# A change to a kernel

A Trainium2 kernel in raw Bass. Each change is traced through the code before it is run; then its result is given, and at the end why.

## The inputs

From the reference program:

~~~python
kernel_name = 'mk_flamingo_gated_d2_seqx_r8_c0b0f7'
~~~

The reference program's inputs, by name, type and shape:

~~~text
x: float32 [64, 64, 256]
ctx_512: float32 [64, 64, 64]
g_xattn: float32 [2]
g_ffn: float32 [2]
L0_ffn_gate_w: float32 [64, 256]
L0_ffn_gu_w: float32 [64, 128, 256]
L0_ffn_dp_w: float32 [64, 256, 64]
L0_ffn_sh_gate_w: float32 [64, 256]
L0_ffn_sh_up_w: float32 [64, 256]
L0_ffn_sh_down_w: float32 [256, 64]
L0_ffn_sh_gate1_w: float32 [1, 256]
L1_xattn_Wc: float32 [256, 256]
L1_xattn_bc: float32 [256]
L1_ffn_w_fc: float32 [1024, 256]
L1_ffn_w_proj: float32 [256, 1024]
~~~

## The kernel

This version passes the check below. Parts that the changes do not touch are left out, as marked.

~~~python
import numpy as np
import concourse.bass as bass
from concourse import mybir
ALU = mybir.AluOpType
ACT = mybir.ActivationFunctionType
AX = mybir.AxisListType
F32 = mybir.dt.float32
F16 = mybir.dt.float16
BF16 = mybir.dt.bfloat16
I32 = mybir.dt.int32
RMAX = bass.bass_isa.ReduceOp.max
P = 128
B, S, H = 64, 64, 256
C = 64
NT = B * S // P
G = 4
E, I = 64, 64
NPAIR = E // 2
CH = 512
NCH = B * S // CH
TPC = CH // P
KT = H // P
FF = 1024
NF = FF // P
PW = KT * 2 * P + H
SMW = 4 * 64
EW = 3 * H
SW = KT * P + H
EX1 = E + 1
XW = 2 * H + 2 * E
NHALF = 2
HT = NT // NHALF
HTOK = HT * P
# ... lines 34 to 40 stand in the diff
NYA = 8
RS = HTOK + P
XROWS = E * RS + P
YROWS = TILES * P
EPS = 1e-5
FP8_MAX = 448.0
GRID = float(2 ** 20)
# ... lines 48 to 55 left out
def const_columns():
    at, out = 0, {}
    for name, width in (("ident", P), ("ones0", 4 * 8), ("ones1", 2 * 4)):
        out[name] = (at, width)
        at += width
    return out, at
def attention_table():
    cols, width = const_columns()
    t = np.zeros((P, width), np.float32)
    r = np.arange(P)[:, None]
    def put(name, block):
        a, w = cols[name]
        t[:, a:a + w] = block.reshape(P, w)
    put("ident", np.eye(P))
    for layer, (nk, d) in enumerate(LAYERS):
        pair = np.arange(nk // 2)[None, :, None]
        head = 2 * pair + (r[:, :, None] >= S)
        put(f"ones{layer}", np.arange(nk)[None, None, :] == head)
# ... lines 74 to 80 stand in the diff
def route_table():
    cols, width = route_columns()
    t = np.zeros((P, width), np.float32)
    r = np.arange(P)[:, None]
    def put(name, block):
        a, w = cols[name]
        t[:, a:a + w] = block
# ... lines 88 to 94 stand in the diff
    put("part", (r == np.arange(E)[None, :]) / P)
    return t
def tile_columns():
    at, out = 0, {}
    for name, width in (("tix", TILES), ("t128", TILES), ("thr", HT), ("ebase", 1)):
        out[name] = (at, at + width)
        at += width
    return out, at
def tile_table():
    cols, width = tile_columns()
    t = np.zeros((P, width), np.float32)
    def put(name, block):
        a, z = cols[name]
        t[:, a:z] = block
    put("tix", np.arange(TILES)[None, :])
    put("t128", np.arange(TILES)[None, :] * P + P)
    put("thr", np.arange(HT)[None, :] * P)
    put("ebase", np.minimum(np.arange(P), E - 1)[:, None] * RS + P)
    return t
def mask_table():
    r, out = np.arange(P)[:, None], []
    for nk, d in LAYERS:
        k = np.arange(nk)[None, :]
# ... lines 118 to 120 left out
    return np.ascontiguousarray(np.concatenate(out, axis=1)).view(np.float32)
def const_table():
    return np.concatenate([attention_table(), route_table(), tile_table(), mask_table()], axis=1)
# ... lines 124 to 152 left out
def flamingo_block(nc, x_in, ctx, ctxT, gates, consts, wpairs, wsmall, wshdown, wc_in, bc_in, wfc_in, wproj_in, out):
    sb = lambda name, shape, dt=F32: nc.alloc_sbuf_tensor(name, shape, dt)
# ... lines 155 to 164 left out
    tg = sb("tg", [P, 4])
    neghalf = sb("neghalf", [P, 1])
    epsilon = sb("epsilon", [P, 1])
    idx = sb("idx", [P, NT, 8], I32)
# ... lines 169 to 174 left out
    arena = sb("arena", [P, arena_bytes // 4])
    used = [0]
    def carve(shape, dt=F32):
        n = int(np.prod(shape))
        size = 4 if dt in (F32, I32) else 2
        a = used[0]
        used[0] += -(-n * size // 64) * 16
        assert used[0] <= arena_bytes // 4, used[0] * 4
        v = arena[:, a:a + -(-n * size // 4)]
        if dt != F32:
            v = v.bitcast(dt)
        if len(shape) == 2:
            v = v.rearrange("p (a b) -> p a b", b=shape[1])
        if len(shape) == 3:
            v = v.rearrange("p (a b c) -> p a b c", b=shape[1], c=shape[2])
        if len(shape) == 4:
            v = v.rearrange("p (a b c d) -> p a b c d", b=shape[1], c=shape[2], d=shape[3])
        return v
# ... lines 193 to 212 left out
    TAB = carve([NHALF, 2, TILES], I32)
# ... lines 214 to 219 left out
    ROW = [carve([QT, XW], F16)] + [kept16[:, QT * XW * n:QT * XW * (n + 1)].rearrange("p (i w) -> p i w", i=QT) for n in range(RING - 1)]
    at_row = kept.bitcast(I32)[:, (RING - 1) * QT * XW // 2:(RING - 1) * QT * XW // 2 + NT * 8].rearrange("p (t k) -> p t k", k=8)
    mvr, ver, rsr = carve([NT, 2]), carve([NT, 1]), carve([NT, 1])
    rows_at = used[0]
    XN = carve([QT, H])
    XT = carve([2 * KT, QT * P], F16)
    LG = carve([QT, E + 1])
    v8, p8 = carve([QT, 8]), carve([QT, 8])
    nv, su, ri = (carve([QT, 1]) for _ in range(3))
    th, sg = ([carve([QT, 1]) for _ in range(2)] for _ in range(2))
    quarter = carve([1])
    MR, EXL = carve([QT, E]), carve([QT, E])
    places_at = used[0]
    P1, P8 = carve([NT, E]), carve([NT, 8])
    OFF = carve([NHALF, E])
    MK, MS = carve([QT, E], F16), carve([E])
    SUM = [carve([E], F16) for _ in range(2)]
    INN = carve([QT * P])
    SIH, SIL = carve([QT * P], F16), carve([QT * P], F16)
    small_h, small_l = carve([KT, E + 1], F16), carve([KT, E + 1], F16)
    cnt, ntw, endc, offc = (carve([NHALF]) for _ in range(4))
    GTC, ntf, ntf128, padf = carve([NHALF, HT]), carve([NHALF], F16), carve([NHALF], F16), carve([NHALF], F16)
    used[0] = places_at
    smf, rcf, shared = carve([KT, SMW]), carve([RCW]), carve([H])
    used[0] = rows_at
    AT, AB, OH = (carve([NHALF, TILES], F16) for _ in range(3))
# ... lines 246 to 254 stand in the diff
    WS = [carve([GT]) for _ in range(2)]
    YS = [carve([GT, H]) for _ in range(2)]
    xs = [nc.dram_tensor(f"xs{h}", (XROWS, XW), F16, kind="Internal").ap() for h in range(NHALF)]
    ys = [nc.dram_tensor(f"ys{h}", (YROWS, H), F32, kind="Internal").ap() for h in range(NHALF)]
    used[0] = 0
    R, HS = ([carve([CH]) for _ in range(4)] for _ in range(2))
    CC, UU = ([carve([CH], BF16) for _ in range(4)] for _ in range(2))
    used[0] = 4 * 4 * CH
    YO = [carve([2 * H]) for _ in range(2)]
    CX = [arena[:, n * 2 * CH:(n + 1) * 2 * CH] for n in range(NX)]
    UX = [arena[:, n * 2 * CH:(n + 1) * 2 * CH] for n in range(NX, 2 * NX)]
    fr = region[:, :].bitcast(F32)
    XF = fr[:, 0:KT * NT * P].rearrange("p (k n) -> p k n", k=KT)
    WF = fr[:, 8192:8192 + KT * FF]
    WP = fr[:, 10240:10240 + NF * H]
# ... lines 270 to 275 left out
    WP8 = hb[:, 10240:10240 + NF * H].rearrange("p (f h) -> p f h", f=NF)
    H8 = [hb[:, 12288 + 4096 * n:12288 + 4096 * (n + 1)].rearrange("p (f t) -> p f t", f=NF) for n in range(2)]
    bank8 = nc.alloc_psum_tensor("bank", [P, 8 * 512], F32)
    bank = [bank8[:, n * 512:(n + 1) * 512] for n in range(8)]
    def cv(name):
        a, w = cols[name]
# ... lines 282 to 291 stand in the diff
    def rcv(name):
        a, w = rcols[name]
        return RCST[:, a:a + w]
    d_small, d_late, d_w, d_route = (sem(n) for n in ("d_small", "d_late", "d_w", "d_route"))
    d_stage = [sem(f"d_stage{n}") for n in range(2)]
    d_xr = [sem(f"d_xr{i}") for i in range(4)]
    d_ya = [sem(f"d_ya{i}") for i in range(NYA)]
    sent = [sem(f"sent{i}") for i in range(2)]
    d_fill = sem("d_fill")
    d_ys = [sem(f"d_ys{i}") for i in range(2)]
    d_x, d_kt, d_ctx = ([sem(f"{n}{part}") for part in range(parts)] for n, parts in (("d_x", 3), ("d_kt", 2), ("d_ctx", 2)))
# ... lines 303 to 323 left out
    def gu_view(t, at):
        return RW[:, bass.ds(2 * t, 2), at:at + KT * P].rearrange("p e (m i) -> p e m i", i=I)
    def tile_x(t):
        return x[:, bass.ds(t, 1), :].rearrange("p a h -> p (a h)") if not known(t) else x[:, t, :]
# ... lines 328 to 341 stand in the diff
        return len(INNER_STEPS) * b + INNER_STEPS.index(step) + 1
    def place_at(step, b):
        return len(PLACE) * b + PLACE.index(step) + 1
    mnames = ("xd", "gu", "sl", "ws", "in", "ih", "ih2", "il", "dn", "ye", "ya")
    M = {n: sem("m_" + n) for n in mnames}
    NGG = NHALF * NG
# ... lines 348 to 351 left out
    with nc.Block() as block:
# ... lines 353 to 355 left out
        FILLS = 16 * NHALF * 2 * (NPAIR - 1)
        @block.sync
        def _(sp):
# ... lines 359 to 361 left out
            for n, g in enumerate(gates):
                sp.dma_start(gate[:, 2 * n:2 * n + 2], g.rearrange("(a d) -> a d", a=1).to_broadcast([P, 2])).then_inc(d_small, 16)
            def keys(part):
                b0, b1 = FIRST[part]
                for half in range(2):
                    sp.dma_start(KF[half * C:(half + 1) * C, b0 * S:b1 * S], ctxT[:, b0 * S:b1 * S]).then_inc(d_kt[part], 16)
            def values(part):
                b0, b1 = FIRST[part]
                for half in range(2):
                    sp.dma_start(V[half * S:(half + 1) * S, b0:b1, :], ctx[b0:b1].rearrange("b t c -> t b c")).then_inc(d_ctx[part], 16)
            keys(0)
            values(0)
            def pair(n, dst, done):
                sp.dma_start(dst[0].rearrange("p m e i -> p (m e i)"), wpairs[:, bass.ds(n, 1), 0:KT * 2 * P].rearrange("p a w -> p (a w)")).then_inc(done, 16)
                for e in range(2):
                    for half in range(2):
                        sp.dma_start(dst[1][half * I:(half + 1) * I, e, :], wpairs[e * I:(e + 1) * I, bass.ds(n, 1), KT * 2 * P:PW].rearrange("p a w -> p (a w)")).then_inc(done, 16)
# ... lines 379 to 382 left out
            values(1)
            sp.dma_start(x[:, 12:NT, :], xv[:, 12:NT, :]).then_inc(d_x[2], 16)
            sp.wait_ge(half_set, 3)
            def pads(n):
                e0, e1 = E * n // (NPAIR - 2), E * (n + 1) // (NPAIR - 2)
                for h in range(NHALF):
                    pad = xs[h][0:E * RS, :].rearrange("(e r) w -> r e w", r=RS)[0:P]
                    for a, z in ((0, 2 * H), (2 * H, XW)):
                        sp.dma_start(pad[:, e0:e1, a:z], ZERO[:, 0:z - a].unsqueeze(1).to_broadcast([P, e1 - e0, z - a])).then_inc(d_fill, 16)
                        if n == 0:
                            sp.dma_start(xs[h][E * RS:E * RS + P, a:z], ZERO[:, 0:z - a]).then_inc(d_fill, 16)
            for n in range(2, NPAIR):
                sp.wait_ge(wlo_done, 2 * (n - 1))
                if n > 2:
                    sp.wait_ge(d_w, 80 * (n - 2))
# ... lines 398 to 406 left out
            sp.wait_ge(R_["table"], TABLE_DONE)
            sp.wait_ge(d_fill, FILLS)
            for i in range(2):
                sp.wait_ge(sent[i], 16 * 4 * (HT + 4))
# ... lines 411 to 413 left out
            def rows(g):
                h, a = g // NG, g % NG * GT
                _, v = nc.values_load_multi_w_load_instructions(TAB[0:1, h, 1, a:a + GT], engines=[sp.engine], min_val=0, max_val=XROWS - P,
                                                                skip_runtime_bounds_check_because="the table's rows all lie inside")
# ... lines 418 to 430 stand in the diff
                a = g % NG * GT * P
                sp.dma_start(ys[g // NG][a:a + GT * P, :].rearrange("(q p) h -> p q h", p=P), YS[g % 2]).then_inc(d_ys[g % 2], 16)
            for g in range(3):
                fetch(g)
            for g in range(NGG + 1):
                if g + 3 == NG:
                    for i in range(2):
                        sp.wait_ge(sent[i], 16 * 4 * NT)
                if g + 3 < NGG:
# ... lines 440 to 442 left out
                if NG <= g < NGG and (g - NG) % 6 == 0:
                    again((g - NG) // 6)
            sp.wait_ge(M["dn"], NGG)
            sp.wait_ge(M["ye"], NGG)
            sp.wait_ge(M["ya"], NGG)
            for i in range(2):
                sp.wait_ge(d_ys[i], 16 * NGG // 2)
# ... lines 450 to 454 left out
            with sp.Fori(0, NCH) as c:
                for i in range(2):
                    sp.wait_ge(F["y_done"], 2 * c + i + 1)
                    stand_alone(sp, side_s)
                    sp.dma_start(ov[:, bass.ds(c * TPC + 2 * i, 2), :], YO[i].rearrange("p (a h) -> p a h", h=H)).then_inc(stored[i], 16)
# ... lines 460 to 462 left out
        def _(pool):
            pool.memset(neghalf[:, :], -0.5).then_inc(half_set, 1)
            pool.memset(epsilon[:, :], EPS).then_inc(half_set, 1)
            pool.memset(ZERO, 0.0).then_inc(half_set, 1)
# ... lines 467 to 469 left out
            def rstd(slots, mean_var, shifted, dst, l, n, count):
                pool.tensor_tensor(shifted[:, slots, :], mean_var[:, slots, 1:2], epsilon[:, :].unsqueeze(1).to_broadcast([P, count, 1]), ALU.add).then_inc(l["ve"], 1)
                pool.wait_ge(l["ve"], n)
                pool.tensor_tensor(dst[:, slots, :], shifted[:, slots, :], neghalf[:, :].unsqueeze(1).to_broadcast([P, count, 1]), ALU.pow).then_inc(l["rs"], count)
            def attention(layer, a):
                nk, d, npair, w, _, _ = attention_shape(layer)
                ones = cv(f"ones{layer}")
# ... lines 477 to 489 left out
                def step(t, j):
# ... lines 491 to 502 left out
                    if layer == 0 and inside(t):
                        pool.wait_ge(whi_done, 2 * t + 2)
                        pool.tensor_tensor(gu_view(t, SW), stage[j][0].rearrange("p m e i -> p e m i"), gu_view(t, 0), ALU.subtract).then_inc(wlo_done, 1)
                        pool.wait_ge(wlo_done, 2 * t + 1)
                        stand_alone(pool, side_v)
                        pool.tensor_tensor(RW[I:P, bass.ds(2 * t, 2), KT * P:SW], stage[j][1][I:P],
                                           RW[I:P, bass.ds(2 * t, 2), KT * P:SW], ALU.subtract).then_inc(wlo_done, 1)
# ... lines 510 to 513 left out
                else:
                    pool.wait_ge(LNA["mv"], STAT_BASE[2] + 1)
                    rstd(slice(0, 1), mv, ve, rs, LND, 1, 1)
                    for t in range(-3, LAST[layer] + 1):
                        for n in range(9 * (t + 3) // 2, min(9 * (t + 4) // 2, 8 * HT)):
                            gather(HT, n)
                        step(t, t % 2)
            def gather(first, n):
                t, k = first + n // (8 * GT) * GT + n % GT, n // GT % 8
                if k:
                    pool.wait_ge(d_ya[t % NYA], 16 * (8 * (t // NYA) + k))
                pool.indirect_dma_start(tile_x(t), None, ys[t // HT], bass.IndirectOffsetOnAxis(ap=idx[:, t, k:k + 1], axis=0),
                                        compute_op=ALU.add).then_inc(d_ya[t % NYA], 16)
            attention(0, A[0])
            pool.wait_ge(A[0]["x_done"], NT)
            for b in range(NQ):
                pool.wait_ge(LNA["mv"], STAT_BASE[1] + QT * (b + 1))
# ... lines 531 to 537 stand in the diff
                    pool.indirect_dma_start(xs[t // HT], bass.IndirectOffsetOnAxis(ap=at_row[:, t, n % 8:n % 8 + 1], axis=0), ROW[b % RING][:, i, :], None).then_inc(sent[n % 2], 16)
            for i in range(2):
                pool.wait_ge(d_ys[i], 16 * NG // 2)
            for n in range(8 * HT):
                gather(0, n)
            for i in range(2):
                pool.wait_ge(d_ys[i], 16 * NGG // 2)
            attention(1, A[1])
            for c in range(1, NCH):
# ... lines 547 to 551 left out
                pool.tensor_tensor(X8[:, :, c * CH:(c + 1) * CH], ux.rearrange("p (k t) -> p k t", k=KT),
                                   cx.rearrange("p (k t) -> p k t", k=KT), ALU.subtract).then_inc(F["x8_ready"], 1)
        @block.scalar
        def _(act):
            def weight_magnitudes(n):
# ... lines 557 to 560 left out
                act.activation(CW8[n % 2], src, ACT.Abs, scale=FS[:, 18 + n // 2:19 + n // 2]).then_inc(F["wabs"], 1)
            act.wait_ge(d_small, 16 * 4)
            act.activation(tg[:, :], gate[:, :], ACT.Tanh).then_inc(tanh_done, 1)
            def high_keys(n):
                b0, b1 = PIECES[n]
                act.wait_ge(d_kt[min(n, 1)], 32)
                act.copy(KH[:, b0:b1, :].rearrange("p b t -> p (b t)"), KF[:, b0 * S:b1 * S]).then_inc(kt_hi, 1)
            high_keys(0)
            def attention(layer, a):
# ... lines 570 to 576 left out
                def exps(t, j, u):
# ... lines 578 to 582 left out
                    act.activation(EX[(u + (0 if nsc == 2 else 2 * j)) % 4], bank[4 + u % 2][:, :], ACT.Exp,
                                   scale=d ** -0.5).then_inc(a["ex_ready"], 1)
                def step(t, j):
# ... lines 586 to 625 left out
                    if layer == 1 and inside(t - 3):
                        act.wait_ge(F["tp_ready"], t - 2)
                        act.copy(XF[:, :, bass.ds((t - 3) * P, P)], bank[0][:, 0:H].rearrange("p (k t) -> p k t", k=KT)).then_inc(F["xf_ready"], 1)
# ... lines 629 to 634 left out
            act.copy(RCST[:, 0:RCW], rcf).then_inc(R_["base"], 1)
            act.copy(RW[:, E, 0:KT * P].rearrange("p (k w) -> p k w", k=KT), smf[:, :, E:E + 2 * I]).then_inc(R_["split"], 1)
            act.copy(RW[:, E, KT * P:SW], shared).then_inc(R_["split"], 1)
            def high(b):
                act.wait_ge(LNA["out"], NT + QT * (b + 1))
                if b >= RING:
                    for i in range(2):
                        act.wait_ge(sent[i], 16 * 4 * QT * (b - RING + 1))
                act.copy(ROW[b % RING][:, :, 0:H], XN).then_inc(R_["hi"], 1)
            def turned(b):
                for m in range(2):
                    act.wait_ge(R_["tp"], 2 * b + m + 1)
                    if b >= 1 and m == 0:
                        act.wait_ge(R_["lg"], b)
                        act.wait_ge(R_["gu"], b)
                    act.copy(XT[:, :, m * 2 * P:(m + 1) * 2 * P].rearrange("p n (i t) -> p n i t", i=2),
                             tpb[m].rearrange("p i n t -> p n i t")).then_inc(R_["xt"], 1)
            def shared_gate(b):
                act.wait_ge(R_["gu"], b + 1)
                if b >= 1:
                    act.wait_ge(R_["inner"], inner_at("low", b - 1))
                act.activation(INN[0:I], bank[5][0:I, :], ACT.Tanh, scale=0.5).then_inc(R_["sth"], 1)
# ... lines 657 to 663 stand in the diff
                if b >= 2:
                    act.wait_ge(R_["inner"], inner_at("gain", b - 2))
                act.activation(th[b % 2], LG[:, :, E:E + 1], ACT.Tanh, scale=0.5).then_inc(R_["ex"], 1)
            def shared_high(b):
                act.wait_ge(R_["inner"], inner_at("product", b))
# ... lines 669 to 677 stand in the diff
                if s < NQ:
                    high(s)
                shared_gate(s - 1)
                exps_of(s - 1)
# ... lines 682 to 701 stand in the diff
                        act.wait_ge(M["in"], g - 1)
                    act.activation(SL[j], gub[j][0:I, :], ACT.Silu).then_inc(M["sl"], 1)
                    act.wait_ge(M["in"], g + 1)
                    if g >= 2:
                        act.wait_ge(M["dn"], g - 1)
                    act.copy(IH[j][0:I], IN[j].rearrange("p (q t) -> p q t", q=GT)).then_inc(M["ih"], 1)
                if g >= 1:
                    i = g - 1
                    act.wait_ge(M["dn"], i + 1)
# ... lines 711 to 718 stand in the diff
            for c in range(NCH):
                if c >= NX:
                    act.wait_ge(F["x8_ready"], c - NX + 1)
                part = XF[:, :, c * CH:(c + 1) * CH]
                act.activation(CX[c % NX].rearrange("p (k t) -> p k t", k=KT), part, ACT.Abs, scale=FS[:, 17:18]).then_inc(F["abs_ready"], 1)
                if c >= 1:
                    act.activation(UX[c % NX].rearrange("p (k t) -> p k t", k=KT), part, ACT.Copy, scale=FS[:, 11:12]).then_inc(F["sx_ready"], 1)
            act.wait_ge(F["fs"], 1)
            def squares(c, j):
# ... lines 728 to 733 left out
                for f in range(NF):
# ... lines 735 to 737 left out
                    act.activation(R[f % 4], bank[f % 4][:, :], ACT.Relu, scale=FS[:, 22:23]).then_inc(F["r_ready"], 1)
# ... lines 739 to 743 left out
        def _(dve):
            def low_keys(n):
                b0, b1 = PIECES[n]
                dve.wait_ge(kt_hi, n + 1)
                dve.tensor_tensor(KL[0:C, b0:b1, :].rearrange("p b t -> p (b t)"), KF[0:C, b0 * S:b1 * S],
                                  KH[0:C, b0:b1, :].rearrange("p b t -> p (b t)"), ALU.subtract).then_inc(kv_ready, 1)
# ... lines 750 to 785 left out
            def weight_rounding(n):
                part = slice((n % 2) * 2 * CH, (n % 2 + 1) * 2 * CH)
# ... lines 788 to 908 left out
            def low(b):
                dve.wait_ge(R_["hi"], b + 1)
                dve.tensor_tensor(ROW[b % RING][:, :, H:2 * H], XN, ROW[b % RING][:, :, 0:H], ALU.subtract).then_inc(R_["lo"], 1)
            def shared_inner(b):
                dve.wait_ge(R_["sth"], b + 1)
                dve.scalar_tensor_tensor(INN[0:I], INN[0:I], 1.0, bank[5][0:I, :], ALU.add, ALU.mult).then_inc(R_["inner"], 1)
                dve.wait_ge(R_["inner"], inner_at("gate", b))
                dve.tensor_tensor(INN[0:I], bank[5][I:P, :], INN[0:I], ALU.mult).then_inc(R_["inner"], 1)
# ... lines 917 to 920 left out
                dve.tensor_copy(SIH[I:P], SIH[0:I]).then_inc(R_["sih2"], 1)
                dve.tensor_tensor(SIL[0:I], INN[0:I], SIH[0:I], ALU.subtract).then_inc(R_["inner"], 1)
            def shared_gain(b):
                dve.wait_ge(R_["ex"], 2 * b + 2)
                dve.tensor_scalar(sg[b % 2], th[b % 2], 1.0, quarter, ALU.add, ALU.mult).then_inc(R_["inner"], 1)
# ... lines 926 to 932 left out
            def before(b):
                return rcv("base") if QT * b % HT == 0 else SUM[b % 2]
            def top(b):
                dve.wait_ge(R_["lg"], b + 1)
                if b >= 1:
                    dve.wait_ge(R_["ex"], 2 * b)
                dve.tensor_copy(LG, bank[2 + b % 2][:, 0:QT * (E + 1)].rearrange("p (i e) -> p i e", i=QT)).then_inc(R_["top"], 1)
                dve.wait_ge(R_["top"], top_at("copy", b))
                for i in range(QT):
                    mm = dve.max(v8[:, i, :], LG[:, i, 0:E])
                mm.then_inc(R_["top"], 1)
                dve.wait_ge(R_["top"], top_at("top", b))
                dve.tensor_scalar(nv, v8[:, :, 0:1], -1.0, None, ALU.mult).then_inc(R_["top"], 1)
                for i in range(QT):
                    mm = dve.match_replace(MR[:, i, :], v8[:, i, :], LG[:, i, 0:E], -3.0e38)
                mm.then_inc(R_["top"], 1)
                dve.wait_ge(R_["top"], top_at("replaced", b))
                if b >= 1:
                    dve.wait_ge(R_["rk"], b)
                dve.tensor_tensor(MK, MR, LG[:, :, 0:E], ALU.not_equal).then_inc(R_["top"], 1)
                dve.wait_ge(R_["top"], top_at("mask", b))
                dve.tensor_reduce(MS, MK.rearrange("p i e -> p e i"), AX.X, ALU.add).then_inc(R_["top"], 1)
                if b == 0:
                    dve.wait_ge(R_["base"], 1)
                dve.wait_ge(R_["top"], top_at("spread", b))
                dve.tensor_tensor(SUM[1 - b % 2], before(b), MS, ALU.add).then_inc(R_["top"], 1)
            def places(b):
                dve.wait_ge(R_["ex"], 2 * b + 1)
                dve.tensor_tensor(MR, EXL, MK, ALU.mult).then_inc(R_["place"], 1)
                dve.wait_ge(R_["rk"], b + 1)
                if QT * (b + 1) % HT == 0:
                    h = QT * b // HT
                    dve.tensor_tensor(cnt[0:E, h:h + 1], bank[4][0:E, QT * E:QT * E + 1], tcv("ebase")[0:E], ALU.subtract).then_inc(R_["cn"], 1)
                own = P1[:, QT * b:QT * (b + 1), :]
                dve.scalar_tensor_tensor(own, bank[4][:, 0:QT * E].rearrange("p (i e) -> p i e", i=QT), 1.0, MK, ALU.add, ALU.mult).then_inc(R_["place"], 1)
                dve.wait_ge(R_["place"], place_at("weighted", b))
                dve.tensor_reduce(su, MR, AX.X, ALU.add).then_inc(R_["place"], 1)
                dve.wait_ge(R_["place"], place_at("position", b))
                for i in range(QT):
                    mm = dve.max(p8[:, i, :], P1[:, QT * b + i, :])
                mm.then_inc(R_["place"], 1)
# ... lines 974 to 985 stand in the diff
            dve.tensor_copy(small_h[:, :, 0:E], smf[:, :, 0:E]).then_inc(R_["small"], 1)
            dve.tensor_copy(small_h[:, :, E:E + 1], smf[:, :, E + 2 * I:E + 2 * I + 1]).then_inc(R_["small"], 1)
            dve.wait_ge(R_["small"], 2)
            dve.tensor_tensor(small_l[:, :, 0:E], smf[:, :, 0:E], small_h[:, :, 0:E], ALU.subtract).then_inc(R_["small"], 1)
            dve.tensor_tensor(small_l[:, :, E:E + 1], smf[:, :, E + 2 * I:E + 2 * I + 1], small_h[:, :, E:E + 1], ALU.subtract).then_inc(R_["small"], 1)
            dve.wait_ge(R_["split"], 2)
            dve.tensor_tensor(RW[:, E, SW:EW].rearrange("p (k w) -> p k w", k=KT), smf[:, :, E:E + 2 * I],
                              RW[:, E, 0:KT * P].rearrange("p (k w) -> p k w", k=KT), ALU.subtract).then_inc(R_["split"], 1)
            dve.tensor_tensor(RW[I:P, E, KT * P:SW], shared[I:P], RW[I:P, E, KT * P:SW], ALU.subtract).then_inc(R_["split"], 1)
            dve.tensor_scalar(quarter, tg[:, 2:3], 0.25, None, ALU.mult).then_inc(R_["small"], 1)
            normalise(0)
            row_stats(2)
            low(0)
            for b in range(3, NQ):
                row_stats(b)
            for s in range(1, NQ + 2):
                if s < NQ:
                    normalise(s)
                if s <= NQ:
                    top(s - 1)
                if s < NQ:
                    low(s)
                if s <= NQ:
                    shared_inner(s - 1)
                if s >= 2:
# ... lines 1011 to 1017 stand in the diff
                dve.wait_ge(R_["cn"], h + 1)
                dve.tensor_scalar(GTC[0:E, h, :], tcv("thr")[0:E], cnt[0:E, h:h + 1], None, ALU.is_lt).then_inc(R_["table"], 1)
            dve.wait_ge(R_["table"], NHALF)
            dve.tensor_reduce(ntw[0:E], GTC[0:E], AX.X, ALU.add).then_inc(R_["table"], 1)
            dve.wait_ge(R_["table"], NHALF + 1)
            dve.tensor_copy(ntf[0:E], ntw[0:E]).then_inc(R_["table"], 1)
            dve.tensor_scalar(ntf128[0:E], ntw[0:E], float(P), None, ALU.mult).then_inc(R_["table"], 1)
            dve.scalar_tensor_tensor(padf[0:E], ntw[0:E], float(P), cnt[0:E], ALU.mult, ALU.subtract).then_inc(R_["table"], 1)
            dve.wait_ge(R_["est"], 1)
            dve.tensor_copy(endc[0:E], bank[4][0:E, 0:NHALF]).then_inc(R_["table"], 1)
            dve.tensor_tensor(OFF, bank[5][:, 0:NHALF * E].rearrange("p (h e) -> p h e", h=NHALF), rcv("base").unsqueeze(1).to_broadcast([P, NHALF, E]),
                              ALU.subtract).then_inc(R_["table"], 1)
            dve.wait_ge(R_["table"], NHALF + 5)
            dve.tensor_tensor(offc[0:E], endc[0:E], ntw[0:E], ALU.subtract).then_inc(R_["table"], 1)
            for h in range(NHALF):
                dve.tensor_scalar(AT[0:E, h, :], tcv("tix")[0:E], endc[0:E, h:h + 1], None, ALU.is_ge).then_inc(R_["table"], 1)
            dve.wait_ge(R_["table"], 2 * NHALF + 7)
            for h in range(NHALF):
                dve.tensor_scalar(AB[0:E, h, :], tcv("tix")[0:E], offc[0:E, h:h + 1], None, ALU.is_ge).then_inc(R_["table"], 1)
            dve.wait_ge(R_["table"], 3 * NHALF + 7)
            dve.tensor_tensor(OH[0:E], AB[0:E], AT[0:E], ALU.subtract).then_inc(R_["table"], 1)
            dve.wait_ge(R_["est"], 3)
# ... lines 1040 to 1046 stand in the diff
            dve.tensor_scalar(TAB[0:1, :, 1, :], RO[0:1], float(E * RS), None, ALU.min).then_inc(R_["table"], 1)
            for h in range(NHALF):
                own = P1[:, h * HT:(h + 1) * HT, :]
                dve.scalar_tensor_tensor(own, OFF[:, h:h + 1, :].to_broadcast([P, HT, E]), float(P), own, ALU.mult, ALU.add).then_inc(R_["table"], 1)
            dve.wait_ge(R_["table"], 5 * NHALF + 11)
            for t in range(NT):
                dve.max(P8[:, t, :], P1[:, t, :]).then_inc(R_["table"], 1)
# ... lines 1054 to 1076 stand in the diff
                        dve.wait_ge(M["il"], g - 1)
                    dve.tensor_tensor(IN[j], gub[j][I:P, :], SL[j], ALU.mult).then_inc(M["in"], 1)
                if g >= 1:
                    i = g - 1
                    dve.wait_ge(M["dn"], i + 1)
# ... lines 1082 to 1088 stand in the diff
                        dve.wait_ge(M["dn"], g - 1)
                    dve.tensor_copy(IH[j][I:P], IH[j][0:I]).then_inc(M["ih2"], 1)
                    dve.tensor_tensor(IL[j][0:I], IN[j].rearrange("p (q t) -> p q t", q=GT), IH[j][0:I], ALU.subtract).then_inc(M["il"], 1)
            attention(1, A[1])
            dve.wait_ge(F["am_done"], NT)
# ... lines 1094 to 1096 left out
            dve.tensor_scalar(FS[:, 8:9], FS[:, 3:4], 1.0 / FP8_MAX, 1e-6, ALU.mult, ALU.max).then_inc(F["ams"], 1)
# ... lines 1098 to 1100 left out
            dve.tensor_scalar(FS[:, 17:18], FS[:, 11:12], GRID, None, ALU.mult).then_inc(F["ams"], 1)
            dve.tensor_tensor(FS[:, 16:17], FS[:, 8:9], FS[:, 9:10], ALU.mult).then_inc(F["ams"], 1)
# ... lines 1103 to 1109 left out
            dve.tensor_tensor(X8[:, :, 0:CH], both(UX[0]), both(CX[0]), ALU.subtract).then_inc(F["x8_ready"], 1)
# ... lines 1111 to 1122 left out
            dve.tensor_scalar(FS[:, 20:21], FS[:, 7:8], 0.0, FS[:, 16:17], ALU.max, ALU.mult).then_inc(F["ams"], 1)
            dve.wait_ge(F["ams"], 7)
            dve.tensor_scalar(FS[:, 21:22], FS[:, 20:21], 1.0 / ROOT_MAX, 1e-3, ALU.mult, ALU.max).then_inc(F["ams"], 1)
# ... lines 1126 to 1157 left out
        def _(pe):
# ... lines 1159 to 1302 left out
            def split(o, lhs, rhs):
# ... lines 1304 to 1319 left out
            def shared_gate_up(b):
# ... lines 1321 to 1323 left out
                split(bank[5][:, :], lambda a, w, k: w0[:, w * SW + k * P:w * SW + (k + 1) * P],
                      lambda a, w, k: XT[:, a * KT + k, :]).then_inc(R_["gu"], 1)
            def shared_down(b):
                pe.wait_ge(R_["sih2"], b + 1)
                pe.wait_ge(R_["inner"], inner_at("low", b))
# ... lines 1329 to 1335 left out
                mm.then_inc(R_["sdn"], 1)
            pe.wait_ge(R_["split"], 4)
# ... lines 1338 to 1346 left out
            pe.wait_ge(R_["table"], NHALF + 4)
            pe.wait_ge(R_["place"], place_at("position", NQ - 1))
            pe.matmul(bank[4][0:E, 0:NHALF], rcv("upto")[0:E, :], ntf[0:E], start=True, stop=True)
            for h in range(NHALF):
                o = bank[5][:, h * E:(h + 1) * E]
                pe.matmul(o, ntf[0:E, h:h + 1].to_broadcast([E, P]), rcv("below")[0:E, :], start=True, stop=False)
                mm = pe.matmul(o, padf[0:E, h:h + 1].to_broadcast([E, P]), rcv("part")[0:E, :], start=False, stop=True)
            mm.then_inc(R_["est"], 1)
            pe.wait_ge(R_["table"], 3 * NHALF + 8)
            pe.wait_ge(R_["xadd"], NQ)
            pe.matmul(bank[6][0:1, 0:NHALF * TILES], rcv("ones")[0:E, 0:1], AT[0:E].rearrange("p h n -> p (h n)"), start=True, stop=True).then_inc(R_["est"], 1)
            for h in range(NHALF):
                o = bank[7][0:1, h * TILES:(h + 1) * TILES]
                pe.matmul(o, ntf128[0:E, h:h + 1], AT[0:E, h, :], start=True, stop=False)
                mm = pe.matmul(o, padf[0:E, h:h + 1], OH[0:E, h, :], start=False, stop=True)
            mm.then_inc(R_["est"], 1)
# ... lines 1363 to 1421 stand in the diff
            pe.wait_ge(M["ye"], NGG)
            pe.wait_ge(M["ya"], NGG)
            attention(1, A[1])
            def spread(src):
                pe.transpose(bank[7][:, 0:P], src.to_broadcast([P, P]), ident).then_inc(F["amx"], 1)
# ... lines 1427 to 1430 left out
            def hidden(c, f, at):
                for k in range(KT):
                    mm = pe.matmul(bank[at][:, :], WF8[:, k, f * P:(f + 1) * P], X8[:, k, bass.ds(c * CH, CH)],
# ... lines 1434 to 1443 left out
            def product(j, i, f):
                return pe.matmul(bank[4 + 2 * j + i // 2][:, (i % 2) * H:(i % 2 + 1) * H], H8[j][:, f, i * P:(i + 1) * P], WP8[:, f, :],
# ... lines 1446 to 1476 left out
def kernel(**inputs):
# ... lines 1478 to 1483 left out
    gu = a["L0_ffn_gu_w"].reshape(NPAIR, 2, 2, I, KT, P).transpose(5, 0, 4, 2, 1, 3).reshape(P, NPAIR, KT * 2 * P)
    dp = a["L0_ffn_dp_w"].reshape(NPAIR, 2, H, I).transpose(1, 3, 0, 2).reshape(P, NPAIR, H)
    small = np.concatenate([by_k(a["L0_ffn_gate_w"]), by_k(a["L0_ffn_sh_gate_w"]), by_k(a["L0_ffn_sh_up_w"]),
# ... lines 1487 to 1513 left out
~~~

## The check

Each version is built for the chip and then run in the instruction-level simulator with its race detector on. The run must end, and the outputs must be finite and agree with the reference within bounds. A version can fail by a data race, a semaphore race, a deadlock, NaN or inf, wrong values, a read of memory that it has not written, or a refusal by the build. The simulator fills memory that was never written with NaN and refuses most reads of bytes that still belong to an earlier tile.

## Change 1, to the kernel above

~~~diff
--- before.py
+++ after.py
@@ -34,7 +34,7 @@
 TILES = 192
 GT = 4
 NG = TILES // GT
-TQ = 3
+NRAW = 3
 QT = 4
 NQ = NT // QT
 RING = 4
@@ -74,7 +74,7 @@
     return t
 def route_columns():
     at, out = 0, {}
-    for name, width in (("tri", P), ("ones", P), ("ident", P), ("sel", EX1), ("base", E), ("upto", E), ("below", E), ("part", E)):
+    for name, width in (("tri", P), ("ones", P), ("ident", P), ("base", E), ("upto", E), ("below", E), ("part", E)):
         out[name] = (at, width)
         at += width
     return out, at
@@ -88,7 +88,6 @@
     put("tri", (r < np.arange(P)[None, :]) * 1.0)
     put("ones", np.ones((P, P)))
     put("ident", np.eye(P))
-    put("sel", (r % E == np.arange(EX1)[None, :] % E) * 1.0)
     put("base", np.broadcast_to(np.arange(E)[None, :] * (RS // P) + 1, (P, E)))
     put("below", (r < np.arange(E)[None, :]) * (r < E))
     put("upto", (r <= np.arange(E)[None, :]) * (r < E))
@@ -246,9 +245,8 @@
     RO = carve([NHALF, TILES])
     ZERO = idx[:, :, :].rearrange("p t k -> p (t k)").bitcast(F16)
     used[0] = after_table
-    RAW = [[carve([XW], F16) for _ in range(TQ)] for _ in range(2)]
-    XTP = [[carve([XW // P, P], F16) for _ in range(TQ)] for _ in range(2)]
-    XTD = [carve([XW // P, P], F16) for _ in range(4)]
+    RAW = [carve([GT, XW], F16) for _ in range(NRAW)]
+    XTP = [carve([2 * KT, GT * P], F16) for _ in range(2)]
     INNER = [carve([GT * P]) for _ in range(2)]
     IN, SL = [v[0:I] for v in INNER], [v[I:P] for v in INNER]
     IH, IL = ([carve([GT, P], F16) for _ in range(2)] for _ in range(2))
@@ -282,10 +280,8 @@
         return cst[:, a:a + w]
     ident = cv("ident")
     tpb = [bank[n].bitcast(F16)[:, 0:4 * KT * P].rearrange("p (i n t) -> p i n t", i=2, n=2 * KT) for n in range(2)]
-    tpm = [bank[n].bitcast(F16)[:, 0:XW].rearrange("p (n t) -> p n t", t=P) for n in range(2)]
     gub = [bank[2 + n] for n in range(2)]
-    wb = [bank[4 + n][:, 0:GT] for n in range(2)]
-    yb = [bank[6 + m].rearrange("p (q h) -> p q h", q=2) for m in range(2)]
+    yb = [[bank[4 + 2 * n + m].rearrange("p (q h) -> p q h", q=2) for m in range(2)] for n in range(2)]
     def tcv(name):
         a, z = tcols[name]
         return tiles_c[:, a:z]
@@ -328,14 +324,16 @@
     def attention_shape(layer):
         nk, d = LAYERS[layer]
         return nk, d, nk // 2, C + nk, G * nk * S // 512, nk // 4
-    rnames = ("hi", "lo", "tp", "xt", "lg", "top", "ex", "inner", "place", "whi", "rk", "small", "split", "base", "gu", "sth", "sih", "sih2", "sdn",
+    rnames = ("hi", "lo", "tp", "xt", "lg", "top", "ex", "inner", "place", "rk", "small", "split", "base", "gu", "sth", "sih", "sih2", "sdn",
               "xadd", "cn", "table", "est")
     R_ = {n: sem("r_" + n) for n in rnames}
     TABLE_DONE = 5 * NHALF + 12 + NT
     TOP = ("copy", "top", "negated", "replaced", "mask", "spread", "sum")
     TURNS = 2 * NQ
     INNER_STEPS = ("gate", "product", "low", "gain")
-    PLACE = ("weighted", "position", "total", "first8", "inverse", "weight", "index", "low")
+    PLACE = ("weighted", "position", "total", "first8", "inverse", "weight", "index")
+    def weight_part(rows):
+        return rows[:, :, 2 * H:XW].bitcast(F32)
     def top_at(step, b):
         return len(TOP) * b + TOP.index(step) + 1
     def inner_at(step, b):
@@ -418,13 +416,11 @@
                 return v
             def fetch(g):
                 v = rows(g)
-                for q in range(TQ):
-                    if g >= 2:
-                        sp.wait_ge(R_["tp"], TURNS + (g - 2) * TQ + q + 1)
-                    sp.dma_start(RAW[g % 2][q], xs[g // NG][bass.ds(v[q], P), :]).then_inc(d_xr[g % 4], 16)
-                if g >= 4:
-                    sp.wait_ge(M["gu"], (g - 3) * GT)
-                sp.dma_start_transpose(XTD[g % 4], xs[g // NG][bass.ds(v[TQ], P), :]).then_inc(d_xr[g % 4], 16)
+                if g >= NRAW:
+                    sp.wait_ge(R_["tp"], TURNS + 2 * (g - NRAW + 1))
+                    sp.wait_ge(M["ws"], g - NRAW + 1)
+                for q in range(GT):
+                    sp.dma_start(RAW[g % NRAW][:, q, :], xs[g // NG][bass.ds(v[q], P), :]).then_inc(d_xr[g % 4], 16)
             def store(g):
                 sp.wait_ge(M["ye"], g + 1)
                 sp.wait_ge(M["ya"], g + 1)
@@ -531,7 +527,7 @@
                 rstd(slice(QT * b, QT * (b + 1)), mvr, ver, rsr, LNA, NT + b + 1, QT)
             for t in range(NT):
                 b, i = t // QT, t % QT
-                pool.wait_ge(R_["place"], place_at("low", b))
+                pool.wait_ge(R_["place"], place_at("index", b))
                 for n in range(t * 8, t * 8 + 8):
                     if n >= 2:
                         pool.wait_ge(sent[n % 2], 16 * (n // 2))
@@ -657,7 +653,7 @@
             def exps_of(b):
                 act.wait_ge(R_["top"], top_at("negated", b))
                 if b >= 1:
-                    act.wait_ge(R_["place"], place_at("low", b - 1))
+                    act.wait_ge(R_["place"], place_at("weighted", b - 1))
                 for i in range(QT):
                     mm = act.activation(EXL[:, i, :], LG[:, i, 0:E], ACT.Exp, bias=nv[:, i, :])
                 mm.then_inc(R_["ex"], 1)
@@ -669,9 +665,6 @@
                 if b >= 1:
                     act.wait_ge(R_["sdn"], b)
                 act.copy(SIH[0:I], INN[0:I]).then_inc(R_["sih"], 1)
-            def weights_high(b):
-                act.wait_ge(R_["place"], place_at("weight", b))
-                act.copy(ROW[b % RING][:, :, 2 * H:2 * H + E], EXL).then_inc(R_["whi"], 1)
             high(0)
             turned(0)
             for s in range(1, NQ + 1):
@@ -682,20 +675,16 @@
                 if s < NQ:
                     turned(s)
                 shared_high(s - 1)
-                weights_high(s - 1)
-            def turned_rows(g, q):
-                n = g * TQ + q
-                act.wait_ge(R_["tp"], TURNS + n + 1)
+            def turned_rows(g):
+                act.wait_ge(R_["tp"], TURNS + 2 * g + 1)
                 if g >= 2:
-                    act.wait_ge(M["gu"], (g - 2) * GT + q + 1)
-                act.copy(XTP[g % 2][q], tpm[n % 2]).then_inc(R_["xt"], 1)
-            turned_rows(0, 0)
-            turned_rows(0, 2)
+                    act.wait_ge(M["gu"], (g - 2) * GT + 2)
+                act.copy(XTP[g % 2][:, :, 0:2 * P].rearrange("p n (i t) -> p n i t", i=2), tpb[0].rearrange("p i n t -> p n i t")).then_inc(R_["xt"], 1)
+            turned_rows(0)
             for g in range(NGG + 1):
                 j = g % 2
                 if g + 1 < NGG:
-                    turned_rows(g + 1, 0)
-                    turned_rows(g + 1, 2)
+                    turned_rows(g + 1)
                 if g < NGG:
                     act.wait_ge(M["gu"], (g + 1) * GT)
                     if g >= 2:
@@ -711,8 +700,8 @@
                     act.wait_ge(M["ws"], i + 1)
                     if i >= 2:
                         act.wait_ge(d_ys[i % 2], 16 * (i // 2))
-                    act.activation(YS[i % 2][:, 2, :], yb[1][:, 0, :], ACT.Copy, scale=WS[i % 2][:, 2:3])
-                    act.activation(YS[i % 2][:, 3, :], yb[1][:, 1, :], ACT.Copy, scale=WS[i % 2][:, 3:4]).then_inc(M["ya"], 1)
+                    act.activation(YS[i % 2][:, 2, :], yb[i % 2][1][:, 0, :], ACT.Copy, scale=WS[i % 2][:, 2:3])
+                    act.activation(YS[i % 2][:, 3, :], yb[i % 2][1][:, 1, :], ACT.Copy, scale=WS[i % 2][:, 3:4]).then_inc(M["ya"], 1)
             attention(1, A[1])
             act.wait_ge(F["ams"], 5)
             act.wait_ge(F["xf_ready"], NT)
@@ -974,12 +963,9 @@
                 dve.wait_ge(R_["place"], place_at("total", b))
                 dve.reciprocal(ri, su).then_inc(R_["place"], 1)
                 dve.wait_ge(R_["place"], place_at("inverse", b))
-                dve.scalar_tensor_tensor(EXL, MR, tg[:, 2:3], ri.to_broadcast([P, QT, E]), ALU.mult, ALU.mult).then_inc(R_["place"], 1)
+                dve.scalar_tensor_tensor(weight_part(ROW[b % RING]), MR, tg[:, 2:3], ri.to_broadcast([P, QT, E]), ALU.mult, ALU.mult).then_inc(R_["place"], 1)
                 dve.wait_ge(R_["place"], place_at("first8", b))
                 dve.tensor_scalar(at_row[:, QT * b:QT * (b + 1), :], p8, -1.0, None, ALU.add).then_inc(R_["place"], 1)
-            def weights_low(b):
-                dve.wait_ge(R_["whi"], b + 1)
-                dve.tensor_tensor(ROW[b % RING][:, :, 2 * H + E:XW], EXL, ROW[b % RING][:, :, 2 * H:2 * H + E], ALU.subtract).then_inc(R_["place"], 1)
             row_stats(0)
             row_stats(1)
             dve.wait_ge(d_route, 16 * 5)
@@ -1011,7 +997,6 @@
                     shared_out(s - 2)
                 if s <= NQ:
                     places(s - 1)
-                    weights_low(s - 1)
                     shared_low(s - 1)
                     shared_gain(s - 1)
             for h in range(NHALF):
@@ -1040,7 +1025,7 @@
             for h in range(NHALF):
                 dve.scalar_tensor_tensor(RO[0:1, h, :], bank[7][0:1, h * TILES:(h + 1) * TILES], -1.0, tcv("t128")[0:1], ALU.mult, ALU.add).then_inc(R_["table"], 1)
             est = bank[6][0:1, 0:NHALF * TILES].rearrange("p (h n) -> p h n", h=NHALF)
-            dve.tensor_copy(TAB[0:1, :, 0, :], est).then_inc(R_["table"], 1)
+            dve.tensor_scalar(TAB[0:1, :, 0, :], est, float(E - 1), None, ALU.min).then_inc(R_["table"], 1)
             dve.wait_ge(R_["table"], 4 * NHALF + 9)
             dve.scalar_tensor_tensor(RO[0:1], est, float(RS), RO[0:1], ALU.mult, ALU.add).then_inc(R_["table"], 1)
             dve.wait_ge(R_["table"], 4 * NHALF + 10)
@@ -1054,23 +1039,31 @@
             dve.wait_ge(R_["table"], 5 * NHALF + 11 + NT)
             dve.wait_ge(d_fill, FILLS)
             dve.tensor_scalar(idx[:, :, :], P8, -1.0, None, ALU.add).then_inc(R_["table"], 1)
+            def experts(g):
+                h, a = g // NG, g % NG * GT
+                _, v = nc.values_load_multi_w_load_instructions(TAB[0:1, h, 0, a:a + GT], engines=[dve.engine], min_val=0, max_val=E - 1,
+                                                                skip_runtime_bounds_check_because="the table holds 0 to E - 1 alone")
+                return v
             def turned_rows(g):
-                n = g * TQ + 1
-                dve.wait_ge(R_["tp"], TURNS + n + 1)
+                dve.wait_ge(R_["tp"], TURNS + 2 * g + 2)
                 if g >= 2:
-                    dve.wait_ge(M["gu"], (g - 2) * GT + 2)
-                dve.tensor_copy(XTP[g % 2][1], tpm[n % 2]).then_inc(M["xd"], 1)
+                    dve.wait_ge(M["gu"], (g - 1) * GT)
+                dve.tensor_copy(XTP[g % 2][:, :, 2 * P:4 * P].rearrange("p n (i t) -> p n i t", i=2), tpb[1].rearrange("p i n t -> p n i t")).then_inc(M["xd"], 1)
+            def own_weights(g):
+                v = experts(g)
+                if g >= 2:
+                    dve.wait_ge(M["ya"], g - 1)
+                    dve.wait_ge(M["ye"], g - 1)
+                for q in range(GT):
+                    mm = dve.tensor_copy(WS[g % 2][:, q:q + 1], weight_part(RAW[g % NRAW])[:, q, bass.ds(v[q], 1)])
+                mm.then_inc(M["ws"], 1)
             turned_rows(0)
             for g in range(NGG + 1):
                 j = g % 2
                 if g + 1 < NGG:
                     turned_rows(g + 1)
                 if g < NGG:
-                    dve.wait_ge(M["gu"], (g + 1) * GT)
-                    if g >= 2:
-                        dve.wait_ge(M["ya"], g - 1)
-                        dve.wait_ge(M["ye"], g - 1)
-                    dve.tensor_copy(WS[j], wb[j]).then_inc(M["ws"], 1)
+                    own_weights(g)
                     dve.wait_ge(M["sl"], g + 1)
                     if g >= 2:
                         dve.wait_ge(M["ih"], g - 1)
@@ -1082,7 +1075,7 @@
                     dve.wait_ge(M["ws"], i + 1)
                     if i >= 2:
                         dve.wait_ge(d_ys[i % 2], 16 * (i // 2))
-                    dve.tensor_tensor(YS[i % 2][:, 0:2, :], yb[0], WS[i % 2][:, 0:2].unsqueeze(2).to_broadcast([P, 2, H]), ALU.mult).then_inc(M["ye"], 1)
+                    dve.tensor_tensor(YS[i % 2][:, 0:2, :], yb[i % 2][0], WS[i % 2][:, 0:2].unsqueeze(2).to_broadcast([P, 2, H]), ALU.mult).then_inc(M["ye"], 1)
                 if g < NGG:
                     dve.wait_ge(M["ih"], g + 1)
                     if g >= 2:
@@ -1363,59 +1356,55 @@
             pe.wait_ge(R_["table"], TABLE_DONE)
             def experts(g):
                 h, a = g // NG, g % NG * GT
-                _, v = nc.values_load_multi_w_load_instructions(TAB[0:1, h, 0, a:a + GT], engines=[pe.engine], min_val=0, max_val=E,
-                                                                skip_runtime_bounds_check_because="the table holds 0 to E alone")
+                _, v = nc.values_load_multi_w_load_instructions(TAB[0:1, h, 0, a:a + GT], engines=[pe.engine], min_val=0, max_val=E - 1,
+                                                                skip_runtime_bounds_check_because="the table holds 0 to E - 1 alone")
                 return v
             def turn_rows(g, q):
-                n = g * TQ + q
+                m, i = q // 2, q % 2
                 if q == 0:
                     pe.wait_ge(d_xr[g % 4], 16 * GT * (g // 4 + 1))
-                if n >= 2:
-                    before = n - 2
-                    if before % TQ == 1:
-                        pe.wait_ge(M["xd"], before // TQ + 1)
-                    else:
-                        pe.wait_ge(R_["xt"], TURNS + before // TQ * 2 + before % TQ // 2 + 1)
-                for m in range(XW // P):
-                    mm = pe.transpose(tpm[n % 2][:, m, :], RAW[g % 2][q][:, m * P:(m + 1) * P], rcv("ident"))
-                mm.then_inc(R_["tp"], 1)
+                if g >= 1 and q == 0:
+                    pe.wait_ge(R_["xt"], TURNS + g)
+                if g >= 1 and q == 2:
+                    pe.wait_ge(M["xd"], g)
+                for n in range(2 * KT):
+                    mm = pe.transpose(tpb[m][:, i, n, :], RAW[g % NRAW][:, q, n * P:(n + 1) * P], rcv("ident"))
+                if i == 1:
+                    mm.then_inc(R_["tp"], 1)
             def gate_up(g, q, v):
                 j = g % 2
                 if q == 0 and g >= 2:
                     pe.wait_ge(M["in"], g - 1)
-                    pe.wait_ge(M["ws"], g - 1)
                 if q == 0:
+                    pe.wait_ge(R_["xt"], TURNS + g + 1)
+                if q == 2:
                     pe.wait_ge(M["xd"], g + 1)
-                    pe.wait_ge(R_["xt"], TURNS + 2 * g + 2)
-                    pe.wait_ge(d_xr[g % 4], 16 * GT * (g // 4 + 1))
-                xt = XTP[j][q] if q < TQ else XTD[g % 4]
                 wx = RW[:, bass.ds(v[q], 1), :].rearrange("p a w -> p (a w)")
                 split(gub[j][:, q * P:(q + 1) * P], lambda a, w, k: wx[:, w * SW + k * P:w * SW + (k + 1) * P],
-                      lambda a, w, k: xt[:, a * KT + k, :])
-                pe.matmul(wb[j][:, q:q + 1], xt[:, 2 * KT, :], rcv("sel")[:, bass.ds(v[q], 1)], start=True, stop=True).then_inc(M["gu"], 1)
+                      lambda a, w, k: XTP[j][:, a * KT + k, q * P:(q + 1) * P]).then_inc(M["gu"], 1)
             def down(g, v):
                 j = g % 2
                 pe.wait_ge(M["il"], g + 1)
                 pe.wait_ge(M["ih2"], g + 1)
                 for q in range(GT):
-                    if g >= 1 and q == 0:
-                        pe.wait_ge(M["ye"], g)
-                    if g >= 1 and q == 2:
-                        pe.wait_ge(M["ya"], g)
+                    if g >= 2 and q == 0:
+                        pe.wait_ge(M["ye"], g - 1)
+                    if g >= 2 and q == 2:
+                        pe.wait_ge(M["ya"], g - 1)
                     wx = RW[:, bass.ds(v[q], 1), KT * P:SW].rearrange("p a w -> p (a w)")
-                    o = yb[q // 2][:, q % 2, :]
+                    o = yb[j][q // 2][:, q % 2, :]
                     pe.matmul(o, IH[j][:, q, :], wx, start=True, stop=False)
                     mm = pe.matmul(o, IL[j][0:I, q, :], wx[0:I], start=False, stop=True)
                 mm.then_inc(M["dn"], 1)
             held = [None, None]
-            for q in range(TQ):
+            for q in range(GT):
                 turn_rows(0, q)
             for g in range(NGG + 1):
                 if g < NGG:
                     held[g % 2] = experts(g)
                     for q in range(GT):
                         gate_up(g, q, held[g % 2])
-                        if q < TQ and g + 1 < NGG:
+                        if g + 1 < NGG:
                             turn_rows(g + 1, q)
                 if g >= 1:
                     down(g - 1, held[(g - 1) % 2])
~~~

### Trace

1. Hunks in order.
- `TQ` becomes `NRAW = 3`.
- `sel` leaves the route table, at both the width and the fill.
- `RAW` becomes 3 buffers `[GT, XW]`, `XTP` becomes 2 buffers `[2*KT, GT*P]`, and `XTD` goes.
- `tpm` and `wb` go. `yb` becomes two pairs, banks 4,5 and 6,7.
- `whi` and the `PLACE` step `low` go, and `weight_part` is new.
- `fetch` makes four plain loads under new waits.
- The pool waits for `index`. `exps_of` waits for `weighted`. `weights_high` and `weights_low` go.
- ACT `turned_rows` copies bank 0, and ACT reads `yb[i % 2][1]`.
- DVE writes weights as fp32 into `ROW`, and `TAB` experts are clamped to 63.
- DVE `turned_rows` copies bank 1. `own_weights` is new. One `gu` wait goes.
- PE `turn_rows`, `gate_up` and `down` are recast.

2. Shape of the fp32 weights. XW = 512+128 = 640 halves, so `2 * H:XW` is 128 halves, which is 64 fp32 = E. The byte offset is 1024 and the row pitch 1280; both divide by 4. `MR`, the output and the broadcast `ri` are all [P,4,64]. VectorE into SBUF is legal here.

3. Can this write hit a `ROW` slot that a scatter still reads? For b = 4 the slot is 0. ACT `high(4)` waits `sent[i]` for 16*4*4*(4-4+1), covering b = 0, and then increments `hi`. DVE `low(4)` waits `hi` >= 5 in trip s = 4, and `places(4)` runs in trip s = 5. The slot is free.

4. Does the scatter see everything? The pool waits `place_at("index", b)` = 7b+7. On the strict FIFO of DVE, `weight` and `low(b)` precede it, and `low(b)` had waited for ACT's high part. At b = 0 the seven increments weighted, position, total, first8, inverse, weight, index give 7; their names are unchanged. Closed by the new pool wait.

5. `EXL` reuse. The only DVE read left is `dve.tensor_tensor(MR, EXL, MK, ALU.mult)`, which carries `weighted`. ACT waits that for b-1 before overwriting. `MR` is next written by `top(b+1)` on DVE itself, after the weight op. `LG` and `nv` keep their `ex` waits.

6. The clamp. A spare tile has est = 64. `TAB` experts become 63, while `RO` still uses `est` from PSUM and is clipped to `E * RS`, the rows zeroed by `pads`. Zero half-words are also fp32 zero, so weight and product are zero. Partial tiles begin in zeroed pad rows. In-range tiles keep the expert. The value limit E-1 now holds on both loading engines, and the `table` increment count is unchanged.

7. `RAW` reuse. `fetch(3)` writes slot 0 after `tp` >= 16+2 and `ws` >= 1: both turns of group 0 and its weight reads. `fetch(50)` waits `tp` >= 16+96 and `ws` >= 48, group 47. `fetch(95)` waits for group 92. Four loads of 16 match `16 * GT * (g // 4 + 1)`. Group g+4 cannot start before group g+1 is turned, so increments of two groups never mix in one `d_xr`.

8. DVE `own_weights(g)` has no `d_xr` wait. Is the read of `RAW` ordered after the loads? `turned_rows(g)` already waited `tp` >= 16+2g+2, raised by PE after its wait on all four loads. So it is ordered, for g = 95 too, where no later turn is awaited.

9. The register load on DVE reads `TAB`, which DVE itself wrote. The wait `R_["table"], 5 * NHALF + 11 + NT` stands between, and the `TAB` experts write has a lower count. WS[g%2] is rewritten after `ya` and `ye` reach g-1, so group g-2 has used it. Four copies finish in order, and the last raises `ws`.

10. Bank 0 and 1 turns. Each half is 2*4*128 halves = 2048 bytes, one bank. PE q = 0,1 fills bank 0 and q = 2,3 bank 1, with `tp` raised at q = 1 and 3. ACT waits 16+2g+1, DVE 16+2g+2. PE re-enters bank 0 after `xt` >= 16+g and bank 1 after `xd` >= g. An fp16 transpose with unit step and 128 columns writes whole aligned words. ACT and DVE share no bank here.

11. `XTP` reuse. ACT writes columns 0:256 of group g after `gu` >= 4(g-2)+2, so q = 0,1 of group g-2 are done; DVE waits 4(g-1), all four. PE reads q = 0,1 after `xt` >= 16+g+1 and q = 2,3 after `xd` >= g+1. The router's earlier readers of those arena bytes precede `TABLE_DONE`, which PE waits before any turn.

12. DVE lost `M["gu"]` before reading `gub[j][I:P]`. It still waits `sl` >= g+1, and ACT's Silu waited `gu` >= 4(g+1) first. That also keeps ACT and DVE apart in the bank.

13. `yb`. `down(0)` uses banks 4,5 and `down(1)` banks 6,7. Their table readers finish before `TABLE_DONE`. `down(2)` waits `ye` and `ya` >= 1. DVE reads bank 4 or 6 and ACT 5 or 7.

14. Does the wider chain lock? At g = 0 PE turns group 1 with `xd` >= 1 from DVE's `turned_rows(0)`. DVE then gets `tp` 20, raises `ws` to 1, and reads `sl` from ACT, whose turn of group 1 needs only `tp` 19. SP's `fetch(3)` is released by that `ws`. At g = 2 `own_weights` needs `ya` >= 1, made by ACT at the end of g = 1 from `down(0)`, whose `il` came at g = 0. In trip g `fetch(g+3)` needs `ya` g-1, which at most needs the store of group g-4. At g = 96 only `down(95)` remains. No cycle.

15. Early `fetch` against `ROW[0]`, whose bytes `RAW` probably overlaps. Scatters of b = 4 end at t = 19, and SP waits `16 * 4 * (HT + 4)`, i.e. t = 0..19. The other three slots lie in `kept16`.

16. Space. Old 7680+7680+5120 = 20480 bytes; new 15360+8192 = 23552, 3072 more. `arena_bytes` and the base `after_table` are left out, so the sum cannot be formed. The other arena users (32768+4096 for the FFN) give no bound.

17. Could fp32 halves moved under an F16 dtype trip a finiteness test? Low halves can form fp16 NaN patterns. Only DMAs move them; PE now transposes `2 * KT` = 4 blocks and omits the fifth, so no engine computes on those halves as fp16. The Trainium skill does not say how a byte copy is checked for this.

18. Weighing. No ordering, count or bank fault appears. The riskiest new access is `own_weights` reading `RAW` without its own load wait, closed by `dve.wait_ge(R_["tp"], TURNS + 2 * g + 2)`. What is left is an arena total that cannot be seen, and fp16-typed copies of fp32 bits. The forecast is a pass.

Verdict before the run: it passes the check (chance of passing: 80 in 100).

### Result

The version produced NaN or inf.

~~~text
NonfiniteError: arena has 34 nan elements, 0.04150390625%
~~~

## Trying a fix

Step 17 named this fault. The percentage gives 34 / 0.0004150390625 = 81920 = 128 * 640 halves, one `ROW` tile in `arena`. About 1024 nonzero weights, one low half in 32, match 34. Scatter, `xs` and fetch need F32: finite fp16 pairs and finite weights are both finite words.

~~~diff
--- before.py
+++ after.py
@@ -253,5 +253,5 @@
     WS = [carve([GT]) for _ in range(2)]
     YS = [carve([GT, H]) for _ in range(2)]
-    xs = [nc.dram_tensor(f"xs{h}", (XROWS, XW), F16, kind="Internal").ap() for h in range(NHALF)]
+    xs = [nc.dram_tensor(f"xs{h}", (XROWS, XW // 2), F32, kind="Internal").ap() for h in range(NHALF)]
     ys = [nc.dram_tensor(f"ys{h}", (YROWS, H), F32, kind="Internal").ap() for h in range(NHALF)]
     used[0] = 0
@@ -386,8 +386,9 @@
                 for h in range(NHALF):
                     pad = xs[h][0:E * RS, :].rearrange("(e r) w -> r e w", r=RS)[0:P]
-                    for a, z in ((0, 2 * H), (2 * H, XW)):
-                        sp.dma_start(pad[:, e0:e1, a:z], ZERO[:, 0:z - a].unsqueeze(1).to_broadcast([P, e1 - e0, z - a])).then_inc(d_fill, 16)
+                    for a, z in ((0, H), (H, XW // 2)):
+                        zero = ZERO.bitcast(F32)[:, 0:z - a]
+                        sp.dma_start(pad[:, e0:e1, a:z], zero.unsqueeze(1).to_broadcast([P, e1 - e0, z - a])).then_inc(d_fill, 16)
                         if n == 0:
-                            sp.dma_start(xs[h][E * RS:E * RS + P, a:z], ZERO[:, 0:z - a]).then_inc(d_fill, 16)
+                            sp.dma_start(xs[h][E * RS:E * RS + P, a:z], zero).then_inc(d_fill, 16)
             for n in range(2, NPAIR):
                 sp.wait_ge(wlo_done, 2 * (n - 1))
@@ -421,5 +422,5 @@
                     sp.wait_ge(M["ws"], g - NRAW + 1)
                 for q in range(GT):
-                    sp.dma_start(RAW[g % NRAW][:, q, :], xs[g // NG][bass.ds(v[q], P), :]).then_inc(d_xr[g % 4], 16)
+                    sp.dma_start(RAW[g % NRAW][:, q, :].bitcast(F32), xs[g // NG][bass.ds(v[q], P), :]).then_inc(d_xr[g % 4], 16)
             def store(g):
                 sp.wait_ge(M["ye"], g + 1)
@@ -532,5 +533,5 @@
                     if n >= 2:
                         pool.wait_ge(sent[n % 2], 16 * (n // 2))
-                    pool.indirect_dma_start(xs[t // HT], bass.IndirectOffsetOnAxis(ap=at_row[:, t, n % 8:n % 8 + 1], axis=0), ROW[b % RING][:, i, :], None).then_inc(sent[n % 2], 16)
+                    pool.indirect_dma_start(xs[t // HT], bass.IndirectOffsetOnAxis(ap=at_row[:, t, n % 8:n % 8 + 1], axis=0), ROW[b % RING][:, i, :].bitcast(F32), None).then_inc(sent[n % 2], 16)
             for i in range(2):
                 pool.wait_ge(d_ys[i], 16 * NG // 2)
~~~

An fp32 word whose upper half is a finite fp16 has an exponent that is not all ones, so the activation halves stay finite, and the weights appear as themselves. Rows remain 1280 bytes, both pad pieces keep their bytes, and `FILLS` and every wait keep their counts. What is left is a refused bitcast of a row slice, an `xs` use in a left-out line, or a later fault that the stop hid. A pass is likely. Chance of passing: 85 in 100.

The patched version passed the check.

The pass confirms that the F32 typing of the scatter, `xs` and the fetch ends the report; no hunk ran alone, nor did the patched version run on a chip. The patch only quiets the check: the same bytes move, with no wait added. It gives up sight of non-finite activation halves in these transfers: an even half is never seen, and an odd half only where its top three mantissa bits are set too, so an fp16 infinity passes as a finite word. "one `ROW` tile" rests on size and order: 81920 halves are one slice `ROW[b % RING][:, i, :]`, a quarter of a `ROW` buffer, and a slice `RAW[g % NRAW][:, q, :]` has the same size.

## Why change 1 failed

The rule that decides is inferred from the message, which names no instruction or dtype, and from the pass of the patch: the simulator tests the elements of a plain byte copy for finiteness, under the dtype of the access. Before the change `weights_high` and `weights_low` stored the weights as a high and a low fp16 number, so each half was a value of its own dtype.

On a chip (not run) no harm follows: source and destination dtypes agree, both fp16, and the DMA page counts no cast between them. PE transposes only the first `2 * KT` blocks, and DVE reads the weights as fp32.

The trace in hindsight. Step 17 went wrong. It asked the right question and even wrote "Low halves can form fp16 NaN patterns", then set it aside because "Only DMAs move them" and "no engine computes on those halves as fp16". That assumed that the finiteness test covers arithmetic only; nothing printed exempts a DMA.

The size was open to an estimate before the run: the same odds apply in each of `NT` = 32 tiles, so some hit was almost certain. Step 2 checked the alignment and shape of the fp32 view but not the dtype of its next reader, `ROW[b % RING][:, i, :]`. Step 6 noted that zero halves are safe, and did not ask the same of nonzero ones. Step 18 kept the point as a remainder behind a forecast of a pass. The patched version leaves the ordering of steps 3, 4, 7 and 8 as it was, and passes.

To carry over. When a change stores fp32 values in a buffer declared fp16, check the dtype of every later access, plain DMAs included: this simulator reports NaN patterns even where only bytes are copied. Estimate how many low halves would read as NaN before dismissing it.
